# Finer interleaving of score, transpose and weighting matmuls in the cross-attention pipeline, with per-chunk waits and reordered ScalarE and VectorE steps

A Trainium2 kernel in raw Bass, reviewed for correctness before it was run.

## The reference

~~~python
import numpy as np
import jax
import jax.numpy as jnp
def _softmax(x, axis=-1):
    return jax.nn.softmax(x, axis=axis)
def _gelu(x):
    return jax.nn.gelu(x, approximate=True)
def _silu(x):
    return jax.nn.silu(x)
def _sigmoid(x):
    return jax.nn.sigmoid(x)
def _layernorm(x, axis=-1, eps=1e-05):
    m = jnp.mean(x, axis=axis, keepdims=True)
    v = jnp.var(x, axis=axis, keepdims=True)
    return (x - m) / jnp.sqrt(v + eps)
def _scatter_add(tgt, idx, src, axis=0):
    return tgt.at[idx].add(src)
def _segment_sum(src, seg, n):
    return jax.ops.segment_sum(src, seg, n)
kernel_name = 'mk_perceiver_d1_seqx_r4_ab7ae9'
def setup_inputs(seed: int=0):
    np.random.seed(seed)
    _w = jnp.asarray
    def _rec_inputs():
        import jax
        import jax.numpy as jnp
        _rk = jax.random.key(seed)
        x = -0.0003929 + 0.9999 * jax.random.normal(jax.random.fold_in(_rk, 1), (1, 128, 256), jnp.float32)
        _lenS = 128 - jax.random.randint(jax.random.fold_in(_rk, 7), (1,), 0, max(1, 128 // 4) + 1, jnp.int32)
        _lenS2 = 12544 - jax.random.randint(jax.random.fold_in(_rk, 8), (1,), 0, max(1, 12544 // 4) + 1, jnp.int32)
        _ctx_1024P = jax.random.normal(jax.random.fold_in(_rk, 11), (1, 16, 256), jnp.float32)
        _ctx_1024c = jax.random.dirichlet(jax.random.fold_in(_rk, 511), 0.3 * jnp.ones((16,), jnp.float32), (1, 12544))
        _ctx_1024t = jnp.einsum('bsk,bkd->bsd', _ctx_1024c, _ctx_1024P)
        _ctx_1024t = _ctx_1024t * jax.lax.rsqrt(jnp.mean(jnp.square(_ctx_1024t)) + 1e-12) * 0.953939
        ctx_1024 = 2.81802e-05 + 1.00001 * (_ctx_1024t + 0.3 * jax.random.normal(jax.random.fold_in(_rk, 611), (1, 12544, 256), jnp.float32))
        return (x, ctx_1024)
    x, ctx_1024 = _rec_inputs()
    def _L0_xattn_setup():
        import jax, jax.numpy as jnp
        import numpy as np
        key = jax.random.key(seed)
        k1, k2, k3, k4 = jax.random.split(key, 4)
        B, L1, L2, D = (32, 128, 128, 256)
        ix = jax.random.normal(k1, (B, L1, D), dtype=jnp.float32)
        iother = jax.random.normal(k2, (B, L2, D), dtype=jnp.float32)
        scale = 1.0 / np.sqrt(D)
        W = jax.random.uniform(k3, (D, D), dtype=jnp.float32, minval=-scale, maxval=scale)
        b = jax.random.uniform(k4, (D,), dtype=jnp.float32, minval=-scale, maxval=scale)
        return {'ix': ix, 'iother': iother, 'W': W, 'b': b}
    _L0_xattn_all = _L0_xattn_setup()
    _L0_xattn_in = {k: v for k, v in _L0_xattn_all.items() if k in ('W', 'b')}
    del _L0_xattn_all
    def _L0_attn_setup():
        import jax, jax.numpy as jnp
        import numpy as np
        D_MODEL = 256
        MAX_LEN = 512
        ORDER = 2
        BATCH = 4
        SEQ = 512
        key = jax.random.key(seed)
        k1, k2, k3, k4 = jax.random.split(key, 4)
        x = jax.random.normal(k1, (BATCH, SEQ, D_MODEL), dtype=jnp.float32)
        proj_w = jax.random.normal(k2, (D_MODEL, D_MODEL * (ORDER + 1)), dtype=jnp.float32) * D_MODEL ** (-0.5)
        proj_b = jax.random.normal(k3, (D_MODEL * (ORDER + 1),), dtype=jnp.float32) * 0.02
        filter_time = jax.random.normal(k4, (ORDER, 1, MAX_LEN, D_MODEL), dtype=jnp.float32) / MAX_LEN ** 0.5
        return {'x': x, 'proj_w': proj_w, 'proj_b': proj_b, 'filter_time': filter_time}
    _L0_attn_all = _L0_attn_setup()
    _L0_attn_in = {k: v for k, v in _L0_attn_all.items() if k in ('proj_w', 'proj_b', 'filter_time')}
    del _L0_attn_all
    def _L0_ffn_setup():
        import jax, jax.numpy as jnp
        import numpy as np
        B, N, D = (4, 1024, 256)
        E, S, F = (16, 64, 512)
        DO = 256
        EPS = 1e-05
        def _layernorm(x, g, b):
            mu = jnp.mean(x, axis=-1, keepdims=True)
            var = jnp.mean(jnp.square(x - mu), axis=-1, keepdims=True)
            return (x - mu) * jax.lax.rsqrt(var + EPS) * g + b
        key = jax.random.key(seed)
        ks = jax.random.split(key, 8)
        d = {'x': jax.random.normal(ks[0], (B, N, D), dtype=jnp.float32), 'norm_g': jnp.ones((D,), jnp.float32), 'norm_b': jnp.zeros((D,), jnp.float32), 'slot_g': jnp.ones((D,), jnp.float32), 'slot_b': jnp.zeros((D,), jnp.float32), 'scale': jnp.ones((1,), jnp.float32), 'slot_embeds': jax.random.normal(ks[1], (E, S, D), jnp.float32) / np.sqrt(D), 'Wg': jax.random.normal(ks[2], (E, D, F), jnp.float32) * np.sqrt(2.0 / (D + F)), 'bg': jnp.zeros((E, F), jnp.float32), 'Wu': jax.random.normal(ks[3], (E, D, F), jnp.float32) * np.sqrt(2.0 / (D + F)), 'bu': jnp.zeros((E, F), jnp.float32), 'Wd': jax.random.normal(ks[4], (E, F, DO), jnp.float32) * np.sqrt(2.0 / (F + DO)), 'bd': jnp.zeros((E, DO), jnp.float32)}
        return d
    _L0_ffn_all = _L0_ffn_setup()
    _L0_ffn_in = {k: v for k, v in _L0_ffn_all.items() if k in ('norm_g', 'norm_b', 'slot_g', 'slot_b', 'scale', 'slot_embeds', 'Wg', 'bg', 'Wu', 'bu', 'Wd', 'bd')}
    del _L0_ffn_all
    return {'x': x, 'ctx_1024': ctx_1024, 'L0_xattn_W': _L0_xattn_in['W'], 'L0_xattn_b': _L0_xattn_in['b'], 'L0_attn_proj_w': _L0_attn_in['proj_w'], 'L0_attn_proj_b': _L0_attn_in['proj_b'], 'L0_attn_filter_time': _L0_attn_in['filter_time'], 'L0_ffn_norm_g': _L0_ffn_in['norm_g'], 'L0_ffn_norm_b': _L0_ffn_in['norm_b'], 'L0_ffn_slot_g': _L0_ffn_in['slot_g'], 'L0_ffn_slot_b': _L0_ffn_in['slot_b'], 'L0_ffn_scale': _L0_ffn_in['scale'], 'L0_ffn_slot_embeds': _L0_ffn_in['slot_embeds'], 'L0_ffn_Wg': _L0_ffn_in['Wg'], 'L0_ffn_bg': _L0_ffn_in['bg'], 'L0_ffn_Wu': _L0_ffn_in['Wu'], 'L0_ffn_bu': _L0_ffn_in['bu'], 'L0_ffn_Wd': _L0_ffn_in['Wd'], 'L0_ffn_bd': _L0_ffn_in['bd']}
def reference(x, ctx_1024, L0_xattn_W, L0_xattn_b, L0_attn_proj_w, L0_attn_proj_b, L0_attn_filter_time, L0_ffn_norm_g, L0_ffn_norm_b, L0_ffn_slot_g, L0_ffn_slot_b, L0_ffn_scale, L0_ffn_slot_embeds, L0_ffn_Wg, L0_ffn_bg, L0_ffn_Wu, L0_ffn_bu, L0_ffn_Wd, L0_ffn_bd):
    import jax
    import jax.numpy as jnp
    def _L0_xattn_ref(ix, iother, W, b):
        import jax, jax.numpy as jnp
        import numpy as np
        ex = jnp.einsum('bld,ed->ble', ix, W) + b
        eother = jnp.einsum('bld,ed->ble', iother, W) + b
        scores = jnp.einsum('bld,bmd->blm', ex, eother)
        attn = jax.nn.softmax(scores, axis=-1)
        aligned = jnp.einsum('blm,bmd->bld', attn, iother)
        return aligned
    def _L0_attn_ref(x, proj_w, proj_b, filter_time):
        import jax, jax.numpy as jnp
        import numpy as np
        D_MODEL = 256
        MAX_LEN = 512
        ORDER = 2
        BATCH = 4
        SEQ = 512
        B, L, D = x.shape
        order, _, max_length, _ = filter_time.shape
        fft_size = 2 * max_length
        p = (jnp.einsum('bld,de->ble', x, proj_w) + proj_b).reshape(B, L, order + 1, D)
        v = p[:, :, 0, :]
        for stage in range(order):
            vf = jnp.fft.rfft(v, n=fft_size, axis=1)
            ff = jnp.fft.rfft(filter_time[stage], n=fft_size, axis=1)
            conv = jnp.fft.irfft(vf * ff, n=fft_size, axis=1)[:, :L, :]
            v = conv * p[:, :, stage + 1, :]
        return v
    def _L0_ffn_ref(x, norm_g, norm_b, slot_g, slot_b, scale, slot_embeds, Wg, bg, Wu, bu, Wd, bd):
        import jax, jax.numpy as jnp
        import numpy as np
        B, N, D = (4, 1024, 256)
        E, S, F = (16, 64, 512)
        DO = 256
        EPS = 1e-05
        def _layernorm(x, g, b):
            mu = jnp.mean(x, axis=-1, keepdims=True)
            var = jnp.mean(jnp.square(x - mu), axis=-1, keepdims=True)
            return (x - mu) * jax.lax.rsqrt(var + EPS) * g + b
        x = _layernorm(x, norm_g, norm_b)
        se = _layernorm(slot_embeds, slot_g, slot_b) * scale
        logits = jnp.einsum('bnd,esd->bnes', x, se)
        dispatch = jax.nn.softmax(logits, axis=1)
        combine = jax.nn.softmax(logits.reshape(x.shape[0], x.shape[1], -1), axis=-1)
        slots = jnp.einsum('bnd,bnes->besd', x, dispatch)
        gate = jax.nn.gelu(jnp.einsum('besd,edf->besf', slots, Wg) + bg[None, :, None, :], approximate=False)
        up = jnp.einsum('besd,edf->besf', slots, Wu) + bu[None, :, None, :]
        eout = jnp.einsum('besf,efo->beso', gate * up, Wd) + bd[None, :, None, :]
        eout = eout.reshape(eout.shape[0], -1, eout.shape[-1])
        return jnp.einsum('bns,bso->bno', combine, eout)
    x = x + _L0_xattn_ref(_layernorm(x, axis=-1), ctx_1024, L0_xattn_W, L0_xattn_b)
    x = x + _L0_attn_ref(_layernorm(x, axis=-1), L0_attn_proj_w, L0_attn_proj_b, L0_attn_filter_time)
    x = x + _L0_ffn_ref(_layernorm(x, axis=-1), L0_ffn_norm_g, L0_ffn_norm_b, L0_ffn_slot_g, L0_ffn_slot_b, L0_ffn_scale, L0_ffn_slot_embeds, L0_ffn_Wg, L0_ffn_bg, L0_ffn_Wu, L0_ffn_bu, L0_ffn_Wd, L0_ffn_bd)
    return x
_drawn_inputs = setup_inputs
def setup_inputs(seed=0):
    import zlib
    import numpy as np
    out = dict(_drawn_inputs(seed))
    spreads = {'L0_ffn_norm_g': (1.0, 0.2),
     'L0_ffn_norm_b': (0.0, 0.1),
     'L0_ffn_slot_g': (1.0, 0.2),
     'L0_ffn_slot_b': (0.0, 0.1),
     'L0_ffn_bg': (0.0, 0.1),
     'L0_ffn_bu': (0.0, 0.1),
     'L0_ffn_bd': (0.0, 0.1)}
    factors = {'L0_attn_proj_b': 24.55}
    for name, (base, spread) in spreads.items():
        noise = np.random.default_rng([zlib.crc32(name.encode()), seed]).standard_normal(out[name].shape)
        drawn = base * np.exp(spread * noise) if base else spread * noise
        out[name] = jnp.asarray(drawn.astype(out[name].dtype))
    for name, factor in factors.items():
        out[name] = (out[name] * factor).astype(out[name].dtype)
    return out
~~~

## The kernel before

This version passed the check below.

Parts that the change does not touch are left out, as marked.

~~~python
import concourse.bass as bass
from concourse import mybir
from contextlib import ExitStack
def perceiver_kernel(nc, x, ctx_in, xattn_W, proj_w, proj_b, filter_time, norm_g, norm_b,
                     scale, slot_embeds, Wg, Wu, Wd, biases, columns, tables, out):
    fp32 = mybir.dt.float32
    fp32r = mybir.dt.float32r
    ALU = mybir.AluOpType
    ACT = mybir.ActivationFunctionType
    AX = mybir.AxisListType
    P = 128
    D = x.shape[2]
    DK = D // P
    KEYS = ctx_in.shape[1]
    TILES = KEYS // P
    GT = 4
    GROUPS = -(-TILES // GT)
    LAST = GROUPS - 1
    LAST_T = TILES - LAST * GT
    RING = 4
    LOOPS = (GROUPS - 5) // RING
    FIRST = 3
    ORDER = filter_time.shape[0]
    E, SL = slot_embeds.shape[0], slot_embeds.shape[1]
    F = Wg.shape[2]
    FC = F // P
    PAIRS = E * SL // P
    SLOTS = E * SL
    WSLOTS = 6
    EARLY = 2
    BSLOTS = 3
    PIECES = ((0, 1), (1, 4), (4, 8))
    FEED = 2 * EARLY
    EPS = 1e-5
    BIG = 3.0e38
    def tiles_of(g):
        return LAST_T if g == LAST else GT
    st = ExitStack()
    with st:
        def sem(name):
            return st.enter_context(nc.semaphore(name))
        def sb(name, shape, dt=fp32, where=st):
            return where.enter_context(nc.sbuf_tensor(name, shape, dt))
        bank = [st.enter_context(nc.psum_tensor(f"bank{i}", [P, 512], fp32)) for i in range(8)]
        tab = sb("tab", [P, 5, P])
        ident, dft_c, dft_s, inv_c, inv_s = (tab[:, i, :] for i in range(5))
        x_sb = sb("x_sb", [P, D])
        x1 = sb("x1", [P, D])
# ... lines 49 to 66 left out
        O = sb("O", [P, D + 2])
# ... lines 68 to 86 left out
        att = ExitStack()
        raw = sb("raw", [P, RING, GT, D], fp32, att)
        cT_hi = sb("cT_hi", [P, 2, DK, GT * P], fp32r, att)
        cT_lo = sb("cT_lo", [P, 2, DK, GT * P], fp32r, att)
        q_hi = sb("q_hi", [P, DK, P], fp32r, att)
        q_lo = sb("q_lo", [P, DK, P], fp32r, att)
        pre = ExitStack()
        W_sb = sb("W_sb", [P, DK, D], fp32, pre)
        WT = sb("WT", [P, DK, D], fp32, pre)
# ... lines 96 to 98 left out
        prob = sb("prob", [P, 2, GT * P], fp32, att)
        pT_hi = sb("pT_hi", [P, 2, GT * P], fp32r, att)
        pT_lo = sb("pT_lo", [P, 2, GT * P], fp32r, att)
        c_hi = sb("c_hi", [P, RING, GT, D + 2], fp32r, att)
        c_lo = sb("c_lo", [P, RING, GT, D], fp32r, att)
# ... lines 104 to 129 left out
        ld_pw = sem("ld_pw")
        ld_raw = [sem(f"ld_raw{i}") for i in range(RING)]
        ld_early = sem("ld_early")
        ld_wgu = [sem(f"ld_wgu{i}") for i in range(WSLOTS)]
# ... lines 134 to 147 left out
        spec_ps, spec_rdy = sem("spec_ps"), sem("spec_rdy")
        cT_ps, cThi_rdy, cTlo_rdy = sem("cT_ps"), sem("cThi_rdy"), sem("cTlo_rdy")
        score_ps, negm_rdy = sem("score_ps"), sem("negm_rdy")
        prob_rdy, alpha_rdy = sem("prob_rdy"), sem("alpha_rdy")
        pT_ps, pThi_rdy, pTlo_rdy = sem("pT_ps"), sem("pThi_rdy"), sem("pTlo_rdy")
        chi_rdy, chi2_rdy, clo_rdy = sem("chi_rdy"), sem("chi2_rdy"), sem("clo_rdy")
        pv_ps, O_upd, one_set, l_rdy = (sem("pv_ps"), sem("O_upd"), sem("one_set"),
                                         sem("l_rdy"))
        proj_ps, v_rdy, freq_ps = sem("proj_ps"), sem("v_rdy"), sem("freq_ps")
# ... lines 157 to 168 left out
        ctx_v = ctx_in[0, :, :].rearrange("(p j) d -> p j d", p=P)
        def times(loop, static):
            return static if loop is None else loop * RING + static
        def twice(loop, static):
            return static if loop is None else loop * (2 * RING) + static
        def raw_count(loop, g):
            n = 16 * (g // RING + 1)
            return n if loop is None else loop * 16 + n
        def load_bias(eng, p):
            s = p % BSLOTS
            for a in range(2):
                eng.dma_start(bias[a * SL:(a + 1) * SL, s, :],
                              biases[2 * p + a:2 * p + a + 1, :].broadcast_to([SL, 2 * F + D])
                              ).then_inc(ld_bias[s], 16)
        def w_gu(slot, which, lo, hi):
            if slot < EARLY:
                return early_gu[:, which, 2 * slot + lo:2 * slot + hi, :, :]
            return late_gu[slot - EARLY][:, which, lo:hi, :, :]
        def w_d(slot, lo, hi):
            if slot < EARLY:
                return early_d[:, 2 * slot + lo:2 * slot + hi, :, :]
            return late_d[slot - EARLY][:, lo:hi, :, :]
        def load_hidden(eng, p):
            for i, w in enumerate((Wg, Wu)):
# ... lines 193 to 199 left out
        XH_BANK = (4, 1)
        def transpose_xh(pe, n):
            pe.wait_ge(xh_rdy, n + 1)
            for k in range(DK):
                last = nc.tensor.transpose(bank[XH_BANK[n]][:, k * P:(k + 1) * P], xh[:, k * P:(k + 1) * P], ident)
            last.then_inc(xhT_ps, 1)
        block = st.enter_context(nc.Block())
        @block.sync
        def _(sp):
            sp.dma_start(x_sb[:, :], x[0, :, :]).then_inc(ld_x, 16)
            sp.dma_start(W_sb[:, :, :], xattn_W.rearrange("(k p) d -> p k d", p=P)).then_inc(ld_W, 16)
            def load_rows(g):
                sp.dma_start(raw[:, g % RING, 0:tiles_of(g), :], ctx_v[:, g * GT:g * GT + tiles_of(g), :]
                             ).then_inc(ld_raw[g % RING], 16)
            load_rows(0)
            load_rows(1)
# ... lines 216 to 221 left out
            with sp.Fori(0, FEED) as n:
                for u in range(RING):
                    sp.wait_ge(score_ps, n * RING + (u + 1))
                    sp.wait_ge(clo_rdy, n * RING + (u + 1))
                    sp.dma_start(raw[:, u, :, :], ctx_v[:, bass.ds(n * (RING * GT) + (RING + u) * GT, GT), :]
                                 ).then_inc(ld_raw[u], 16)
                    if u < 2:
                        sp.dma_start(early_gu[:, u, bass.ds(n, 1), :, :].rearrange("p e k f -> p (e k) f"),
                                     (Wg, Wu)[u][bass.ds(n, 1), :, :].rearrange("e (k p) f -> p (e k) f", p=P)
                                     ).then_inc(ld_early, 16)
                    elif u == 2:
                        sp.dma_start(early_d[:, bass.ds(n, 1), :, :].rearrange("p e c o -> p (e c) o"),
                                     Wd[bass.ds(n, 1), :, :].rearrange("e (c p) o -> p (e c) o", p=P)
                                     ).then_inc(ld_early, 16)
            for g in range(RING * (FEED + 1), GROUPS):
                sp.wait_ge(score_ps, g - RING + 1)
                sp.wait_ge(clo_rdy, g - RING + 1)
                load_rows(g)
                if g == RING * (FEED + 1):
# ... lines 241 to 247 left out
            for p in range(BSLOTS):
                load_bias(sp, p)
            sp.wait_ge(clo_rdy, GROUPS)
            sp.wait_ge(score_ps, GROUPS)
            load_hidden(sp, EARLY)
            load_hidden(sp, EARLY + 1)
            sp.wait_ge(pv_ps, GROUPS)
            load_down(sp, EARLY)
            load_down(sp, EARLY + 1)
# ... lines 257 to 271 left out
                load_bias(sp, p)
            for p in range(WSLOTS, PAIRS):
                reload_hidden(p)
                reload_down(p)
                reload_bias(p - WSLOTS + BSLOTS)
            for p in range(PAIRS - WSLOTS + BSLOTS, PAIRS):
                reload_bias(p)
            sp.wait_ge(res_rdy, 1)
            sp.dma_start(out[0, :, :], x1[:, :]).then_inc(st_out, 16)
            sp.wait_ge(st_out, 16)
        LT_BANK = (6, 7, 0)
        DISP_BANK = (2, 3, 1)
        SLOTS_AT = (((1, 0), (1, P)), ((4, 0), (5, 0)), ((5, 0), (1, 0)))
        UP_BANK = (2, 0)
        SE_BANK = (6, 3, 2, 6)
        @block.tensor
        def _(pe):
            def keep_busy(n):
                for _ in range(n):
                    nc.tensor.transpose(bank[0][:, 0:P], ident, ident)
            pe.wait_ge(idle_set, 1)
            for _ in range(4):
                nc.tensor.matmul(bank[7][:, 0:D], O[:, 0:P], O[:, 0:D], start=True, stop=True)
            pe.wait_ge(ld_ident, 16)
            pe.wait_ge(ld_W, 16)
            for d in range(DK):
                for e in range(DK):
                    last = nc.tensor.transpose(bank[6 + d][:, e * P:(e + 1) * P],
                                               W_sb[:, e, d * P:(d + 1) * P], ident)
                last.then_inc(WT_ps, 1)
            transpose_xh(pe, 0)
            def spectrum(o):
                pe.wait_ge(ld_filt, 16)
                pe.wait_ge(ld_tab, 16)
                nc.tensor.matmul(bank[4 + o][:, 0:D], dft_s, filt[:, o, :], start=True, stop=True)
                nc.tensor.matmul(bank[4 + o][:, D:2 * D], dft_c, filt[:, o, :], start=True, stop=True
                                 ).then_inc(spec_ps, 1)
            def transpose_ctx(loop, g, slot, chunks=range(DK)):
                pe.wait_ge(ld_raw[slot], raw_count(loop, g))
                for h in chunks:
                    if loop is not None or g >= 1:
                        pe.wait_ge(cTlo_rdy, twice(loop, 2 * (g - 1) + h + 1))
                    for t in range(tiles_of(g) if loop is None else GT):
                        last = nc.tensor.transpose(bank[h][:, t * P:(t + 1) * P],
                                                   raw[:, slot, t, h * P:(h + 1) * P], ident)
                    last.then_inc(cT_ps, 1)
            def scores(loop, g, n):
                pe.wait_ge(cTlo_rdy, twice(loop, 2 * g + 2))
                if g == 0:
                    pe.wait_ge(q_rdy, 1)
                if g >= 2:
                    pe.wait_ge(negm_rdy, times(loop, g - 1))
                r = g % 2
                for h in range(DK):
                    nc.tensor.matmul(bank[2 + r][:, 0:n], q_hi[:, h, :], cT_hi[:, r, h, 0:n],
                                     start=(h == 0), stop=False)
                    nc.tensor.matmul(bank[2 + r][:, 0:n], q_hi[:, h, :], cT_lo[:, r, h, 0:n],
                                     start=False, stop=False)
                    last = nc.tensor.matmul(bank[2 + r][:, 0:n], q_lo[:, h, :], cT_hi[:, r, h, 0:n],
                                            start=False, stop=(h == DK - 1))
                last.then_inc(score_ps, 1)
            def transpose_prob(loop, g, nt):
                pe.wait_ge(prob_rdy, times(loop, g + 1))
                if g >= 2:
                    pe.wait_ge(pTlo_rdy, times(loop, g - 1))
                for t in range(nt):
                    last = nc.tensor.transpose(bank[4 + g % 2][:, t * P:(t + 1) * P],
                                               prob[:, g % 2, t * P:(t + 1) * P], ident)
                last.then_inc(pT_ps, 1)
            def weigh(loop, g, slot, nt):
                pe.wait_ge(pTlo_rdy, times(loop, g + 1))
                pe.wait_ge(clo_rdy, times(loop, g + 1))
                if g == 0:
                    pe.wait_ge(one_set, 1)
                if loop is not None or g >= 2:
                    pe.wait_ge(O_upd, times(loop, g - 1))
                r = g % 2
                for t in range(nt):
                    ph, pl = pT_hi[:, r, t * P:(t + 1) * P], pT_lo[:, r, t * P:(t + 1) * P]
                    nc.tensor.matmul(bank[6 + r][:, 0:D + 2], ph, c_hi[:, slot, t, :],
                                     start=(t == 0), stop=False)
                    nc.tensor.matmul(bank[6 + r][:, 0:D], ph, c_lo[:, slot, t, :],
                                     start=False, stop=False)
                    last = nc.tensor.matmul(bank[6 + r][:, 0:D + 2], pl, c_hi[:, slot, t, :],
                                            start=False, stop=(t == nt - 1))
                last.then_inc(pv_ps, 1)
            def step(loop, i):
                if i + 1 < GROUPS:
                    transpose_ctx(loop, i + 1, (i + 1) % RING)
                if i < GROUPS:
                    scores(loop, i, GT * P if loop is not None else tiles_of(i) * P)
                if 1 <= i <= GROUPS:
                    transpose_prob(loop, i - 1, GT if loop is not None else tiles_of(i - 1))
                if i >= 2:
                    weigh(loop, i - 2, (i - 2) % RING, GT if loop is not None else tiles_of(i - 2))
            transpose_ctx(None, 0, 0, (0,))
            pe.wait_ge(WT_rdy, DK)
            pe.wait_ge(xhT_rdy, 1)
            for e in range(DK):
                for d in range(DK):
                    last = nc.tensor.matmul(bank[(2, 5)[e]][:, 0:P], WT[:, d, e * P:(e + 1) * P],
                                            xhT[:, d, :], start=(d == 0), stop=(d == DK - 1))
                last.then_inc(exT_ps, 1)
            transpose_ctx(None, 0, 0, (1,))
            pe.wait_ge(exT_rdy, DK)
            for d in range(DK):
                for e in range(DK):
                    nc.tensor.matmul(bank[3][:, d * P:(d + 1) * P], W_sb[:, e, d * P:(d + 1) * P],
                                     exT[:, e, :], start=(e == 0), stop=(e == DK - 1))
            for e in range(DK):
                last = nc.tensor.matmul(bank[3][:, 2 * P:2 * P + 1], exT[:, e, :], col[:, 0, e:e + 1],
                                        start=(e == 0), stop=(e == DK - 1))
            last.then_inc(q_ps, 1)
            for i in range(FIRST):
                step(None, i)
            with pe.Fori(0, LOOPS) as n:
                for u in range(RING):
                    step(n, FIRST + u)
            for i in range(FIRST + RING * LOOPS, GROUPS + 2):
                step(None, i)
            pe.wait_ge(pTlo_rdy, GROUPS)
            for o in range(ORDER):
                spectrum(o)
            keep_busy(2)
            transpose_xh(pe, 1)
            keep_busy(4)
            pe.wait_ge(xhT_rdy, 2)
            pe.wait_ge(ld_pw, 32)
            def project(lo, hi, b):
                for k in range(DK):
                    last = nc.tensor.matmul(bank[b][:, 0:hi - lo], xhT[:, k, :], pw[:, k, lo:hi],
                                            start=(k == 0), stop=(k == DK - 1))
                last.then_inc(proj_ps, 1)
            def transpose_slots(n):
                k, half = n // 2, n % 2
                pe.wait_ge(se_rdy, 2 + half)
                if n == 3:
                    pe.wait_ge(seT_rdy, 1)
                for j in range(4):
                    last = nc.tensor.transpose(bank[SE_BANK[n]][:, j * P:(j + 1) * P],
                                               se[:, 4 * half + j, k * P:(k + 1) * P], ident)
                last.then_inc(seT_ps, 1)
            project(0, D, 2)
            project(D, 2 * D, 3)
            pe.wait_ge(spec_rdy, 2 * ORDER)
            for o in range(ORDER):
# ... lines 418 to 425 left out
                if o == 0:
                    project(2 * D, 3 * D, 7)
                else:
                    for n in range(4):
                        transpose_slots(n)
                    keep_busy(6)
            pe.wait_ge(z_rdy, 1)
            for k in range(DK):
                last = nc.tensor.transpose(bank[(7, 1)[k]][:, k * P:(k + 1) * P], xh[:, k * P:(k + 1) * P], ident)
            last.then_inc(zT_ps, 1)
            keep_busy(4)
# ... lines 437 to 444 left out
            def transpose_logits(n):
                lo, hi = PIECES[n]
                pe.wait_ge(L_rdy, n + 1)
                for c in range(lo, hi):
                    last = nc.tensor.transpose(bank[LT_BANK[n]][:, (c - lo) * P:(c - lo + 1) * P],
                                               comb[:, c * P:(c + 1) * P], ident)
                last.then_inc(LT_ps, 1)
            def transpose_dispatch(n):
                lo, hi = PIECES[n]
                pe.wait_ge(dT_rdy, n + 1)
                for c in range(lo, hi):
                    last = nc.tensor.transpose(bank[DISP_BANK[n]][:, (c - lo) * P:(c - lo + 1) * P],
                                               dT[:, c, :], ident)
                last.then_inc(disp_ps, 1)
            def gather(n):
# ... lines 460 to 466 left out
            def combine_transpose(half):
# ... lines 468 to 470 left out
                for j in range(4):
                    c = 4 * half + j
                    last = nc.tensor.transpose(bank[5][:, j * P:(j + 1) * P], comb[:, c * P:(c + 1) * P], ident)
                last.then_inc(combT_ps, 1)
            logits(0)
# ... lines 476 to 483 left out
            def hidden_of(p, which, b, done):
                s = p % WSLOTS
                if p < EARLY:
                    pe.wait_ge(ld_early, 16 * 3 * FEED)
                else:
                    pe.wait_ge(ld_wgu[s], 32)
                for k in range(DK):
# ... lines 491 to 508 left out
            def hidden_transpose(p):
# ... lines 510 to 512 left out
                for c in range(FC):
                    last = nc.tensor.transpose(bank[3][:, c * P:(c + 1) * P], hid[:, c * P:(c + 1) * P], ident)
                last.then_inc(hidT_ps, 1)
            def mix_of(p):
# ... lines 517 to 554 left out
        def _(act):
            act.dma_start(ident, tables[:, 0, :]).then_inc(ld_ident, 16)
            act.dma_start(col[:, :, :], columns).then_inc(ld_col, 16)
            act.dma_start(scale_b[:, :], scale.rearrange("(a n) -> a n", a=1).broadcast_to([P, 1])
# ... lines 559 to 561 left out
            for h in range(DK):
                act.wait_ge(cT_ps, h + 1)
                nc.scalar.activation(cT_hi[:, 0, h, :], bank[h][:, :], ACT.Copy).then_inc(cThi_rdy, 1)
                if h == 0:
                    act.wait_ge(ld_col, 16)
# ... lines 567 to 569 left out
            act.wait_ge(q_ps, 1)
            nc.scalar.activation(q_hi[:, :, :].rearrange("p k q -> p (k q)"), bank[3][:, 0:D], ACT.Copy,
                                 scale=-1.0).then_inc(qhi_rdy, 1)
            def spectrum(o):
                act.wait_ge(spec_ps, o + 1)
                nc.scalar.activation(spec[:, o, 0:2, :].rearrange("p a d -> p (a d)"), bank[4 + o][:, :], ACT.Copy
                                     ).then_inc(spec_rdy, 1)
                nc.scalar.activation(spec[:, o, 2, :], bank[4 + o][:, 0:D], ACT.Copy, scale=-1.0
                                     ).then_inc(spec_rdy, 1)
            def ctx_hi(loop, g, n):
                for h in range(DK):
                    act.wait_ge(cT_ps, twice(loop, 2 * g + h + 1))
                    if g >= 2:
                        act.wait_ge(score_ps, times(loop, g - 1))
                    nc.scalar.activation(cT_hi[:, g % 2, h, 0:n], bank[h][:, 0:n], ACT.Copy
                                         ).then_inc(cThi_rdy, 1)
            def rows_hi(loop, g, slot, nt):
                act.wait_ge(ld_raw[slot], raw_count(loop, g))
                if loop is not None or g >= RING:
                    act.wait_ge(pv_ps, times(loop, g - RING + 1))
                nc.scalar.activation(c_hi[:, slot, nt // 2:nt, 0:D], raw[:, slot, nt // 2:nt, :], ACT.Copy
                                     ).then_inc(chi2_rdy, 1)
            def prob_hi(loop, g, n):
                act.wait_ge(pT_ps, times(loop, g + 1))
                if g >= 2:
                    act.wait_ge(pv_ps, times(loop, g - 1))
                nc.scalar.activation(pT_hi[:, g % 2, 0:n], bank[4 + g % 2][:, 0:n], ACT.Copy
                                     ).then_inc(pThi_rdy, 1)
            def exps(loop, g, n):
                act.wait_ge(negm_rdy, times(loop, g + 1))
                if g >= 2:
                    act.wait_ge(pT_ps, times(loop, g - 1))
                nc.scalar.activation(prob[:, g % 2, 0:n], nsc[:, g % 2, 0:n], ACT.Exp, scale=-1.0,
                                     bias=negm[:, g % RING:g % RING + 1]).then_inc(prob_rdy, 1)
                nc.scalar.activation(alpha[:, g % RING:g % RING + 1],
                                     negm[:, (g - 1) % RING:(g - 1) % RING + 1], ACT.Exp, scale=-1.0,
                                     bias=negm[:, g % RING:g % RING + 1]).then_inc(alpha_rdy, 1)
            def step(loop, i):
                full = loop is not None
                if i + 1 < GROUPS:
                    ctx_hi(loop, i + 1, (GT if full else tiles_of(i + 1)) * P)
                    rows_hi(loop, i + 1, (i + 1) % RING, GT if full else tiles_of(i + 1))
                if 1 <= i <= GROUPS:
                    prob_hi(loop, i - 1, (GT if full else tiles_of(i - 1)) * P)
                if i < GROUPS:
                    exps(loop, i, (GT if full else tiles_of(i)) * P)
            rows_hi(None, 0, 0, GT)
            ctx_hi(None, 1, GT * P)
            rows_hi(None, 1, 1, GT)
            ctx_hi(None, 2, GT * P)
            exps(None, 0, GT * P)
            rows_hi(None, 2, 2, GT)
            prob_hi(None, 0, GT * P)
            exps(None, 1, GT * P)
            for i in range(2, FIRST):
                step(None, i)
            with act.Fori(0, LOOPS) as n:
                for u in range(RING):
                    step(n, FIRST + u)
            for i in range(FIRST + RING * LOOPS, GROUPS + 1):
                step(None, i)
            for o in range(ORDER):
                spectrum(o)
            act.wait_ge(gs_rdy, 1)
            for n in range(4):
                act.wait_ge(seT_ps, n + 1)
                k, half = n // 2, n % 2
                nc.scalar.activation(seT[:, k, half * 512:(half + 1) * 512], bank[SE_BANK[n]][:, :],
                                     ACT.Identity, scale=col[:, 1, k:k + 1], bias=col[:, 2, k:k + 1]
                                     ).then_inc(seT_rdy, 1)
            act.wait_ge(zT_ps, 1)
            k = 1
            nc.scalar.activation(xnT[:, k, :], bank[1][:, k * P:(k + 1) * P], ACT.Identity,
                                 scale=col[:, 3, k:k + 1], bias=col[:, 4, k:k + 1]).then_inc(xnT_rdy, 1)
            def copy_logits(n):
                lo, hi = PIECES[n]
                act.wait_ge(L_ps, n + 1)
                act.wait_ge(L_rdy, n)
                nc.scalar.activation(comb[:, lo * P:hi * P], bank[3 + n][:, 0:(hi - lo) * P], ACT.Copy
                                     ).then_inc(L_rdy, 1)
            def exp_dispatch(n):
                lo, hi = PIECES[n]
                act.wait_ge(cmax_rdy, n + 1)
                for c in range(lo, hi):
# ... lines 654 to 693 left out
        def _(pool):
# ... lines 695 to 700 left out
            power(0, rstd[:, 0:1], mv[:, 1:2], 1)
            def split_ctx(loop, g, slot, nt):
                pool.wait_ge(ld_raw[slot], raw_count(loop, g))
                if loop is not None or g >= RING:
                    pool.wait_ge(pv_ps, times(loop, g - RING + 1))
                nc.gpsimd.tensor_tensor(c_hi[:, slot, 0:nt // 2, 0:D], raw[:, slot, 0:nt // 2, :],
                                        zero[:, 0:1].unsqueeze(2).broadcast_to([P, nt // 2, D]), ALU.add
                                        ).then_inc(chi_rdy, 1)
                pool.wait_ge(chi_rdy, times(loop, g + 1))
                pool.wait_ge(chi2_rdy, times(loop, g + 1))
                nc.gpsimd.tensor_tensor(c_lo[:, slot, 0:nt, :], raw[:, slot, 0:nt, :],
                                        c_hi[:, slot, 0:nt, 0:D].bitcast(fp32), ALU.subtract
                                        ).then_inc(clo_rdy, 1)
            for g in range(RING):
                split_ctx(None, g, g, GT)
# ... lines 716 to 723 left out
        def _(dve):
# ... lines 725 to 738 left out
            nc.vector.memset(O[:, :], 0.0).then_inc(idle_set, 1)
            nc.vector.memset(negm[:, RING - 1:RING], BIG)
            nc.vector.memset(c_hi[:, :, :, D:D + 2].bitcast(fp32), 1.0).then_inc(one_set, 1)
            dve.wait_ge(ld_x, 16)
            norm(0, x_sb[:, :], xh[:, :], xh_rdy)
            dve.wait_ge(WT_ps, 2)
            nc.vector.tensor_copy(WT[:, 1, :], bank[7][:, 0:D]).then_inc(WT_rdy, 1)
            dve.wait_ge(xhT_ps, 1)
            nc.vector.tensor_copy(xhT[:, :, :].rearrange("p k t -> p (k t)"), bank[XH_BANK[0]][:, 0:D]).then_inc(xhT_rdy, 1)
            dve.wait_ge(ld_col, 16)
            dve.wait_ge(exT_ps, 1)
            nc.vector.tensor_scalar(exT[:, 0, :], bank[2][:, 0:P], col[:, 0, 0:1], None, ALU.add
                                    ).then_inc(exT_rdy, 1)
            dve.wait_ge(ld_scale, 16)
            for i in (1, 2):
                last = nc.vector.tensor_scalar(col[:, i, :], col[:, i, :], scale_b[:, 0:1], None, ALU.mult)
            last.then_inc(gs_rdy, 1)
            def slot_stats(loop, j):
                if loop is None:
                    if j == 0:
                        dve.wait_ge(ld_se, 16)
                    nc.vector.bn_stats(se_stat[:, j, :], se[:, j, :]).then_inc(stat_rdy, 1)
                else:
                    nc.vector.bn_stats(se_stat[:, bass.ds(loop + j, 1), :].rearrange("p j s -> p (j s)"),
                                       se[:, bass.ds(loop + j, 1), :].rearrange("p j d -> p (j d)")
                                       ).then_inc(stat_rdy, 1)
            def slot_variance():
                dve.wait_ge(stat_rdy, PAIRS)
                for j in range(PAIRS):
                    last = nc.vector.bn_aggr(se_mv[:, j, :], se_stat[:, j, :])
                link(last)
                nc.vector.tensor_scalar(se_mv[:, :, 1], se_mv[:, :, 1], EPS, None, ALU.add).then_inc(var_rdy, 1)
            def slot_norm(lo, hi):
                for j in range(lo, hi):
                    last = nc.vector.tensor_scalar(se[:, j, :], se[:, j, :], se_mv[:, j, 0:1],
                                                   se_rstd[:, j:j + 1], ALU.subtract, ALU.mult)
                last.then_inc(se_rdy, 1)
            def ctx_lo(loop, g, n):
                for h in range(DK):
                    dve.wait_ge(cThi_rdy, twice(loop, 2 * g + h + 1))
                    nc.vector.tensor_tensor(cT_lo[:, g % 2, h, 0:n], bank[h][:, 0:n],
                                            cT_hi[:, g % 2, h, 0:n].bitcast(fp32), ALU.subtract
                                            ).then_inc(cTlo_rdy, 1)
            def running_max(loop, g, n):
                r = g % RING
                dve.wait_ge(score_ps, times(loop, g + 1))
                if g >= 1:
                    dve.wait_ge(negm_rdy, times(loop, g))
                if g >= 2:
                    dve.wait_ge(prob_rdy, times(loop, g - 1))
                nc.vector.tensor_scalar(nsc[:, g % 2, 0:n], bank[2 + g % 2][:, 0:n], s0[:, 0:1],
                                        negm[:, (g - 1) % RING:(g - 1) % RING + 1], ALU.subtract, ALU.min,
                                        accum_out=negm[:, r:r + 1]).then_inc(negm_rdy, 1)
            def prob_lo(loop, g, n):
                dve.wait_ge(pThi_rdy, times(loop, g + 1))
                nc.vector.tensor_tensor(pT_lo[:, g % 2, 0:n], bank[4 + g % 2][:, 0:n],
                                        pT_hi[:, g % 2, 0:n].bitcast(fp32), ALU.subtract).then_inc(pTlo_rdy, 1)
            def update_output(loop, g, ones=2):
                r = g % RING
                dve.wait_ge(alpha_rdy, times(loop, g + 1))
                dve.wait_ge(pv_ps, times(loop, g + 1))
                if g >= 1:
                    dve.wait_ge(O_upd, times(loop, g))
                nc.vector.scalar_tensor_tensor(out=O[:, 0:D + ones], in0=O[:, 0:D + ones],
                                               scalar=alpha[:, r:r + 1],
                                               in1=bank[6 + g % 2][:, 0:D + ones], op0=ALU.mult, op1=ALU.add
                                               ).then_inc(O_upd, 1)
            def step(loop, i):
                full = loop is not None
                if i + 1 < GROUPS:
                    ctx_lo(loop, i + 1, (GT if full else tiles_of(i + 1)) * P)
                if i < GROUPS:
                    running_max(loop, i, (GT if full else tiles_of(i)) * P)
                if 1 <= i <= GROUPS:
                    prob_lo(loop, i - 1, (GT if full else tiles_of(i - 1)) * P)
                if i >= 2:
                    if i - 2 < LAST - 1:
                        update_output(loop, i - 2)
            ctx_lo(None, 0, GT * P)
            dve.wait_ge(qhi_rdy, 1)
            nc.vector.scalar_tensor_tensor(out=q_lo[:, :, :].rearrange("p k q -> p (k q)"), in0=bank[3][:, 0:D],
                                           scalar=-1.0,
                                           in1=q_hi[:, :, :].rearrange("p k q -> p (k q)").bitcast(fp32),
                                           op0=ALU.mult, op1=ALU.subtract).then_inc(q_rdy, 1)
            nc.vector.tensor_copy(s0[:, :], bank[3][:, 2 * P:2 * P + 1]).then_inc(s0_rdy, 1)
            dve.wait_ge(s0_rdy, 1)
            for i in range(FIRST):
                step(None, i)
                slot_stats(None, i)
            with dve.Fori(0, LOOPS) as n:
                for u in range(RING):
                    step(n, FIRST + u)
                    if u == 0:
                        slot_stats(n, FIRST)
            for i in range(FIRST + RING * LOOPS, GROUPS + 2):
                step(None, i)
            r = LAST % RING
            update_output(None, LAST - 1)
            dve.wait_ge(O_upd, LAST)
            dve.wait_ge(alpha_rdy, GROUPS)
            dve.wait_ge(pv_ps, GROUPS)
            nc.vector.scalar_tensor_tensor(out=lsum[:, :], in0=O[:, D:D + 1], scalar=alpha[:, r:r + 1],
                                           in1=bank[6 + LAST % 2][:, D:D + 1], op0=ALU.mult, op1=ALU.add
                                           ).then_inc(l_rdy, 1)
            dve.wait_ge(l_rdy, 1)
            nc.vector.reciprocal(linv[:, :], lsum[:, :]).then_inc(l_rdy, 1)
            update_output(None, LAST, 0)
            dve.wait_ge(O_upd, GROUPS)
            dve.wait_ge(l_rdy, 2)
            link(nc.vector.scalar_tensor_tensor(out=x1[:, :], in0=O[:, 0:D], scalar=linv[:, 0:1], in1=x_sb[:, :],
                                                op0=ALU.mult, op1=ALU.add))
# ... lines 850 to 858 left out
            for o in range(ORDER):
# ... lines 860 to 868 left out
                if o + 1 < ORDER:
# ... lines 870 to 872 left out
                    link(nc.vector.tensor_tensor(p_sb[:, 2 * D:3 * D], bank[7][:, 0:D], pb[:, 2 * D:3 * D],
                                                 ALU.add))
                else:
                    link(nc.vector.tensor_tensor(xn[:, :], bank[5][:, 0:D], p_sb[:, (o + 1) * D:(o + 2) * D],
                                                 ALU.mult))
# ... lines 878 to 909 left out
            def copy_slots(n):
                lo, hi = PIECES[n]
                b, at = SLOTS_AT[n][0]
                if n == 0:
                    dve.wait_ge(slots_ps, 2)
                    nc.vector.tensor_copy(slotsT[:, :, lo * P:hi * P],
                                          bank[b][:, 0:DK * P].rearrange("p (k s) -> p k s", k=DK)
                                          ).then_inc(slots_rdy, 1)
                else:
                    dve.wait_ge(slots_ps, 2 * n + 1)
                    nc.vector.tensor_copy(slotsT[:, 0, lo * P:hi * P], bank[b][:, at:at + (hi - lo) * P]
# ... lines 921 to 975 left out
def spectrum_tables(np, n):
    t = np.arange(n)[:, None]
    w = 2.0 * np.pi * (np.arange(n)[None, :] + 0.5) / (2 * n)
    c, s = np.cos(t * w), np.sin(t * w)
    return np.stack([np.eye(n), c, s, c.T / n, s.T / n], axis=1).astype(np.float32)
_INS = ['x', 'ctx_1024', 'L0_xattn_W', 'L0_attn_proj_w', 'L0_attn_proj_b', 'L0_attn_filter_time',
        'L0_ffn_norm_g', 'L0_ffn_norm_b', 'L0_ffn_scale', 'L0_ffn_slot_embeds', 'L0_ffn_Wg', 'L0_ffn_Wu', 'L0_ffn_Wd']
def kernel(**inputs):
# ... lines 984 to 989 left out
    def add(name, a):
        arrays[name] = a
        args.append(nc.dram_tensor(name, a.shape, _mybir.dt.from_np(a.dtype), kind="ExternalInput").ap())
# ... lines 993 to 999 left out
    args.append(nc.dram_tensor("out_0_dram", (1, 128, 256), _mybir.dt.from_np(_np.dtype("float32")),
                               kind="ExternalOutput").ap())
    perceiver_kernel(nc, *args)
    return _run(nc, [arrays], core_ids=[0]).results[0]["out_0_dram"]
~~~

## The change

The attention loop over context groups keeps TensorE waiting on whole-group handoffs. The change cuts each PE stage into single matmuls or transposes and weaves them together, so score matmuls alternate with the next group's context transposes, and weighting alternates with probability transposes. Scores start on the high part of a chunk as soon as ScalarE has written it, and wait for the low part only at the matmul that reads it. ScalarE moves its row copy to the end of its step, and VectorE computes the running maximum between the two low-part chunks.

~~~diff
--- before.py
+++ after.py
@@ -305,75 +305,99 @@
                 pe.wait_ge(ld_tab, 16)
                 nc.tensor.matmul(bank[4 + o][:, 0:D], dft_s, filt[:, o, :], start=True, stop=True)
                 nc.tensor.matmul(bank[4 + o][:, D:2 * D], dft_c, filt[:, o, :], start=True, stop=True
                                  ).then_inc(spec_ps, 1)
-            def transpose_ctx(loop, g, slot, chunks=range(DK)):
-                pe.wait_ge(ld_raw[slot], raw_count(loop, g))
-                for h in chunks:
-                    if loop is not None or g >= 1:
-                        pe.wait_ge(cTlo_rdy, twice(loop, 2 * (g - 1) + h + 1))
-                    for t in range(tiles_of(g) if loop is None else GT):
-                        last = nc.tensor.transpose(bank[h][:, t * P:(t + 1) * P],
-                                                   raw[:, slot, t, h * P:(h + 1) * P], ident)
-                    last.then_inc(cT_ps, 1)
-            def scores(loop, g, n):
-                pe.wait_ge(cTlo_rdy, twice(loop, 2 * g + 2))
-                if g == 0:
+            def transpose_ctx(loop, g, j):
+                h, t = j // GT, j % GT
+                nt = GT if loop is not None else tiles_of(g)
+                if j == 0:
+                    pe.wait_ge(ld_raw[g % RING], raw_count(loop, g))
+                if t == 0 and (loop is not None or g >= 1):
+                    pe.wait_ge(cTlo_rdy, twice(loop, 2 * (g - 1) + h + 1))
+                if t < nt:
+                    last = nc.tensor.transpose(bank[h][:, t * P:(t + 1) * P],
+                                               raw[:, g % RING, t, h * P:(h + 1) * P], ident)
+                    if t == nt - 1:
+                        last.then_inc(cT_ps, 1)
+            def score(loop, g, j):
+                n = (GT if loop is not None else tiles_of(g)) * P
+                h, r = j // 3, g % 2
+                if j == 0 and g >= 2:
+                    pe.wait_ge(negm_rdy, times(loop, g - 1))
+                if j == 0 and g == 0:
                     pe.wait_ge(q_rdy, 1)
-                if g >= 2:
-                    pe.wait_ge(negm_rdy, times(loop, g - 1))
-                r = g % 2
-                for h in range(DK):
+                if j % 3 == 0:
+                    pe.wait_ge(cThi_rdy, twice(loop, 2 * g + h + 1))
                     nc.tensor.matmul(bank[2 + r][:, 0:n], q_hi[:, h, :], cT_hi[:, r, h, 0:n],
                                      start=(h == 0), stop=False)
-                    nc.tensor.matmul(bank[2 + r][:, 0:n], q_hi[:, h, :], cT_lo[:, r, h, 0:n],
+                elif j % 3 == 1:
+                    nc.tensor.matmul(bank[2 + r][:, 0:n], q_lo[:, h, :], cT_hi[:, r, h, 0:n],
                                      start=False, stop=False)
-                    last = nc.tensor.matmul(bank[2 + r][:, 0:n], q_lo[:, h, :], cT_hi[:, r, h, 0:n],
+                else:
+                    pe.wait_ge(cTlo_rdy, twice(loop, 2 * g + h + 1))
+                    last = nc.tensor.matmul(bank[2 + r][:, 0:n], q_hi[:, h, :], cT_lo[:, r, h, 0:n],
                                             start=False, stop=(h == DK - 1))
-                last.then_inc(score_ps, 1)
-            def transpose_prob(loop, g, nt):
-                pe.wait_ge(prob_rdy, times(loop, g + 1))
-                if g >= 2:
-                    pe.wait_ge(pTlo_rdy, times(loop, g - 1))
-                for t in range(nt):
+                    if h == DK - 1:
+                        last.then_inc(score_ps, 1)
+            def transpose_prob(loop, g, t):
+                nt = GT if loop is not None else tiles_of(g)
+                if t == 0:
+                    pe.wait_ge(prob_rdy, times(loop, g + 1))
+                    if g >= 2:
+                        pe.wait_ge(pTlo_rdy, times(loop, g - 1))
+                if t < nt:
                     last = nc.tensor.transpose(bank[4 + g % 2][:, t * P:(t + 1) * P],
                                                prob[:, g % 2, t * P:(t + 1) * P], ident)
-                last.then_inc(pT_ps, 1)
-            def weigh(loop, g, slot, nt):
-                pe.wait_ge(pTlo_rdy, times(loop, g + 1))
-                pe.wait_ge(clo_rdy, times(loop, g + 1))
-                if g == 0:
-                    pe.wait_ge(one_set, 1)
-                if loop is not None or g >= 2:
-                    pe.wait_ge(O_upd, times(loop, g - 1))
-                r = g % 2
-                for t in range(nt):
-                    ph, pl = pT_hi[:, r, t * P:(t + 1) * P], pT_lo[:, r, t * P:(t + 1) * P]
+                    if t == nt - 1:
+                        last.then_inc(pT_ps, 1)
+            def weigh(loop, g, j):
+                nt = GT if loop is not None else tiles_of(g)
+                t, r, slot = j // 3, g % 2, g % RING
+                if t >= nt:
+                    return
+                if j == 0:
+                    pe.wait_ge(pTlo_rdy, times(loop, g + 1))
+                    pe.wait_ge(clo_rdy, times(loop, g + 1))
+                    if g == 0:
+                        pe.wait_ge(one_set, 1)
+                    if loop is not None or g >= 2:
+                        pe.wait_ge(O_upd, times(loop, g - 1))
+                ph, pl = pT_hi[:, r, t * P:(t + 1) * P], pT_lo[:, r, t * P:(t + 1) * P]
+                if j % 3 == 0:
                     nc.tensor.matmul(bank[6 + r][:, 0:D + 2], ph, c_hi[:, slot, t, :],
                                      start=(t == 0), stop=False)
+                elif j % 3 == 1:
                     nc.tensor.matmul(bank[6 + r][:, 0:D], ph, c_lo[:, slot, t, :],
                                      start=False, stop=False)
+                else:
                     last = nc.tensor.matmul(bank[6 + r][:, 0:D + 2], pl, c_hi[:, slot, t, :],
                                             start=False, stop=(t == nt - 1))
-                last.then_inc(pv_ps, 1)
+                    if t == nt - 1:
+                        last.then_inc(pv_ps, 1)
             def step(loop, i):
-                if i + 1 < GROUPS:
-                    transpose_ctx(loop, i + 1, (i + 1) % RING)
-                if i < GROUPS:
-                    scores(loop, i, GT * P if loop is not None else tiles_of(i) * P)
-                if 1 <= i <= GROUPS:
-                    transpose_prob(loop, i - 1, GT if loop is not None else tiles_of(i - 1))
-                if i >= 2:
-                    weigh(loop, i - 2, (i - 2) % RING, GT if loop is not None else tiles_of(i - 2))
-            transpose_ctx(None, 0, 0, (0,))
+                for j in range(6):
+                    if i < GROUPS:
+                        score(loop, i, j)
+                    if i + 1 < GROUPS:
+                        transpose_ctx(loop, i + 1, j)
+                for j in range(12):
+                    if i >= 2:
+                        weigh(loop, i - 2, j)
+                    if j < 2 and i + 1 < GROUPS:
+                        transpose_ctx(loop, i + 1, 6 + j)
+                    if 2 <= j < 6 and 1 <= i <= GROUPS:
+                        transpose_prob(loop, i - 1, j - 2)
+            for j in range(GT):
+                transpose_ctx(None, 0, j)
             pe.wait_ge(WT_rdy, DK)
             pe.wait_ge(xhT_rdy, 1)
             for e in range(DK):
                 for d in range(DK):
                     last = nc.tensor.matmul(bank[(2, 5)[e]][:, 0:P], WT[:, d, e * P:(e + 1) * P],
                                             xhT[:, d, :], start=(d == 0), stop=(d == DK - 1))
                 last.then_inc(exT_ps, 1)
-            transpose_ctx(None, 0, 0, (1,))
+            for j in range(GT, 2 * GT):
+                transpose_ctx(None, 0, j)
             pe.wait_ge(exT_rdy, DK)
             for d in range(DK):
                 for e in range(DK):
                     nc.tensor.matmul(bank[3][:, d * P:(d + 1) * P], W_sb[:, e, d * P:(d + 1) * P],
@@ -607,13 +631,14 @@
             def step(loop, i):
                 full = loop is not None
                 if i + 1 < GROUPS:
                     ctx_hi(loop, i + 1, (GT if full else tiles_of(i + 1)) * P)
-                    rows_hi(loop, i + 1, (i + 1) % RING, GT if full else tiles_of(i + 1))
                 if 1 <= i <= GROUPS:
                     prob_hi(loop, i - 1, (GT if full else tiles_of(i - 1)) * P)
                 if i < GROUPS:
                     exps(loop, i, (GT if full else tiles_of(i)) * P)
+                if i + 1 < GROUPS:
+                    rows_hi(loop, i + 1, (i + 1) % RING, GT if full else tiles_of(i + 1))
             rows_hi(None, 0, 0, GT)
             ctx_hi(None, 1, GT * P)
             rows_hi(None, 1, 1, GT)
             ctx_hi(None, 2, GT * P)
@@ -772,10 +797,10 @@
                 for j in range(lo, hi):
                     last = nc.vector.tensor_scalar(se[:, j, :], se[:, j, :], se_mv[:, j, 0:1],
                                                    se_rstd[:, j:j + 1], ALU.subtract, ALU.mult)
                 last.then_inc(se_rdy, 1)
-            def ctx_lo(loop, g, n):
-                for h in range(DK):
+            def ctx_lo(loop, g, n, chunks=range(DK)):
+                for h in chunks:
                     dve.wait_ge(cThi_rdy, twice(loop, 2 * g + h + 1))
                     nc.vector.tensor_tensor(cT_lo[:, g % 2, h, 0:n], bank[h][:, 0:n],
                                             cT_hi[:, g % 2, h, 0:n].bitcast(fp32), ALU.subtract
                                             ).then_inc(cTlo_rdy, 1)
@@ -805,11 +830,13 @@
                                                ).then_inc(O_upd, 1)
             def step(loop, i):
                 full = loop is not None
                 if i + 1 < GROUPS:
-                    ctx_lo(loop, i + 1, (GT if full else tiles_of(i + 1)) * P)
+                    ctx_lo(loop, i + 1, (GT if full else tiles_of(i + 1)) * P, (0,))
                 if i < GROUPS:
                     running_max(loop, i, (GT if full else tiles_of(i)) * P)
+                if i + 1 < GROUPS:
+                    ctx_lo(loop, i + 1, (GT if full else tiles_of(i + 1)) * P, (1,))
                 if 1 <= i <= GROUPS:
                     prob_lo(loop, i - 1, (GT if full else tiles_of(i - 1)) * P)
                 if i >= 2:
                     if i - 2 < LAST - 1:
~~~

## The check

The check is the build for the chip, then a run in the instruction-level simulator with its race detector on. The run must end, and the outputs must be finite and agree with the reference within bounds. The ways it can end:

A. it passes
B. a data race: two accesses to the same memory (SBUF, PSUM or DRAM) that nothing orders, a PSUM bank conflict among them
C. a semaphore race: a wait that different increments can meet, or an increment or clear that is not ordered with a wait and can change what the wait sees
D. deadlock or hang: instructions wait on each other for ever, whether the build finds the cycle, the simulator stops, or the run times out
E. NaN or inf turns up in an output or on the way
F. wrong values: finite, but they differ from the reference by more than the check allows
G. a read of memory that was never written or still holds another tile's data, or an access out of bounds
H. the build refuses the kernel: no space, an operand or instruction that the hardware rules do not allow, or a check of the builder such as low-precision accumulation
I. the chip stops the program with an error

## The review, before the run

Constants: TILES = 98, GROUPS = 25, LAST_T = 2, LOOPS = 5. Static steps are 0–2 and 23–26, and the loop covers 3–22.

**Counts.**
- `cT_ps` rises at t = nt-1 of each chunk, so twice per group. Group 24 (nt = 2) increments at j = 1 and j = 5.
- `score_ps` rises once per group at j = 5. `pT_ps` and `pv_ps` rise once per group, and for group 24 at t = 1 and j = 5.
- `cThi_rdy`, now also waited on by PE, is incremented only by ScalarE, in order.

**Deadlock.**
- PE step i needs `cThi_rdy`/`cTlo_rdy` up to 2i+2, `pTlo_rdy` >= i-1 and `prob_rdy` >= i. All come from step i-1 of the other engines.
- `ctx_hi(2)` precedes `exps(0)` on ScalarE. PE issues `transpose_ctx(2, 7)` before `transpose_prob(0, 0)`, so that order holds.
- `rows_hi(i+1)` after `exps(i)` delays `clo_rdy` but closes no cycle, because `weigh(i-2)` needs only `rows_hi(i-2)`.

**Banks 0 and 1.** The wait on `cTlo_rdy` at t = 0 covers both readers of the previous group's chunk. Safe.

**cT_hi and cT_lo.** `ctx_hi(g)` waits `score_ps` >= g-1. `ctx_lo(g)` inherits that through `cThi_rdy`. Safe.

**raw ring.** `score_ps` and `clo_rdy` still cover the PE, ScalarE and GpSimd readers. Safe.

**Banks 4–7.** The `pTlo_rdy` and `O_upd` waits are kept at the first piece. The open accumulation groups sit in different banks from the interleaved transposes. Safe.

**c_hi.** PE still reaches `chi2_rdy` through `clo_rdy`. Safe.

**Numerics.** Only the order of the three score products changes.

**Banks 2 and 3: least trust.** For g >= 2, `negm_rdy` >= g-1 protects the bank. Group 0 uses bank 2, whose `exT` read is covered by `exT_rdy`. Group 1 uses bank 3 and has neither wait.

Bank 3 earlier held the projected query in columns 0:256 and the bias score in column 256. VectorE reads it twice. `q_lo` signals `q_rdy`; afterwards `nc.vector.tensor_copy(s0[:, :], bank[3][:, 2 * P:2 * P + 1]).then_inc(s0_rdy, 1)` signals only `s0_rdy`. PE's `q_rdy` wait therefore covers `q_lo` but not the later copy.

In the old code, `scores` for group 1 began with `cTlo_rdy` >= 4. VectorE runs `ctx_lo(1)` after `dve.wait_ge(s0_rdy, 1)`, so that wait also ordered the `s0` read before the overwrite.

In the new code, `score(1, 0)` waits only `cThi_rdy` >= 3, then writes `bank[2 + r][:, 0:n]`, which is bank 3 columns 0:512, with start set. Searching for another path:
- PE's step 0 waits on `cTlo_rdy` reach only 1 and 2. Those are group 0 chunks, issued before `q_lo`.
- ScalarE's `ctx_hi(1)` waits only `cT_ps` >= 3 and 4. The ScalarE work between `q_hi` and it waits only on a load.
- ScalarE first hears from VectorE after `s0` in `exps(0)`, which comes after `ctx_hi(1)` and `ctx_hi(2)`.
- The first PE wait that implies `s0` is `cTlo_rdy` >= 3 in `transpose_ctx(2, 0)`, issued just after `score(1, 0)`.

So a VectorE read of bank 3 column 256 and a PE write of the same column have no ordering edge. The Trainium skill's PSUM page says engines sharing a bank and quadrant must be kept apart by semaphores.

In time the copy is tiny, and six wide matmuls, eight transposes and a ScalarE copy lie between. Values would probably be right, and a detector that looked only at actual overlap would miss it. The existing same-engine waits (`s0_rdy`, `O_upd`, `l_rdy`) suggest ordering itself is checked. A PE wait on `s0_rdy` before group 1's scores would close the gap.

Chances: A 0.18, B 0.74, C 0.02, D 0.02, E 0.005, F 0.015, G 0.005, H 0.01, I 0.005.

Forecast: B

## The result

The version failed with a data race.

~~~text
PsumBankConflict: PSUM bank conflict (core 0): PE WRITE(bank3) and the earlier DVE READ(bank3) both use PSUM bank 3, partitions 0-31, and nothing orders them: the earlier instruction is DVE instruction #16 and engine PE is only synchronized with DVE instructions through #15. Two engines may not access one 2048-byte PSUM bank within the same 32-partition quadrant at the same time, reads included and whether or not their bytes overlap (here partitions 0-127 on DVE and 0-127 on PE): the bank is one single-ported RAM per partition and the hardware does not arbitrate. On trn2 the NEFF runs to completion and NRT reports TRAINIUM_NC_ERROR_TYPE_PSUM_COLLISION (NRT_EXEC_COMPLETED_WITH_ERR, code 1004), a colliding read can return corrupted data and a colliding Activation or DVE write is mostly dropped; measured for every pairing of a PE write, an Activation read or write and a DVE read or write in one block, clean across quadrants and across banks. Order the two with a semaphore wait, or put them on different banks. (neuron-cc's scheduler fences such pairs, in a pass concourse does not run; Tile serializes the accesses to each PSUM bank.)
Prior Instruction I-1429 : DVE TensorCopy out=[dt.float32@s0_set:[[1, 128], [1, 1]]] in=[dt.float32@bank3_set+256:[[512, 128], [1, 1]]]  update:S[s0_rdy]++1
Current Instruction I-268 :  PE Matmult wait:S[cThi_rdy]>=3 out=[dt.float32@bank3_set:[[512, 128], [1, 512]]] in=[dt.float32r@cT_hi_set+1024:[[2048, 128], [1, 512]], dt.float32r@q_hi_set:[[256, 128], [1, 128]]] start_tensor_calc=True stop_tensor_calc=False tile_size=(128, 128) tile_position=(0, 0) 
~~~

## The repair

A later version passed the same check. Against the failing version:

~~~diff
--- before.py
+++ after.py
@@ -319,18 +319,20 @@
                     if t == nt - 1:
                         last.then_inc(cT_ps, 1)
             def score(loop, g, j):
                 n = (GT if loop is not None else tiles_of(g)) * P
                 h, r = j // 3, g % 2
                 if j == 0 and g >= 2:
                     pe.wait_ge(negm_rdy, times(loop, g - 1))
                 if j == 0 and g == 0:
                     pe.wait_ge(q_rdy, 1)
+                if j == 0 and loop is None and g == 1:
+                    pe.wait_ge(s0_rdy, 1)
                 if j % 3 == 0:
                     pe.wait_ge(cThi_rdy, twice(loop, 2 * g + h + 1))
                     nc.tensor.matmul(bank[2 + r][:, 0:n], q_hi[:, h, :], cT_hi[:, r, h, 0:n],
                                      start=(h == 0), stop=False)
                 elif j % 3 == 1:
                     nc.tensor.matmul(bank[2 + r][:, 0:n], q_lo[:, h, :], cT_hi[:, r, h, 0:n],
                                      start=False, stop=False)
                 else:
                     pe.wait_ge(cTlo_rdy, twice(loop, 2 * g + h + 1))
~~~

## Why

**The two accesses.** VectorE reads bank 3 twice during setup. The `q_lo` instruction reads columns 0:256 and signals `q_rdy`. The next instruction, `nc.vector.tensor_copy(s0[:, :], bank[3][:, 2 * P:2 * P + 1]).then_inc(s0_rdy, 1)`, reads column 256 and signals only `s0_rdy`. It is the tool's prior instruction: input `bank3_set+256`, update `S[s0_rdy]++1`.

The current instruction is the first score matmul of group 1. Its wait, `cThi_rdy` >= 3, is `twice(None, 2 * 1 + 0 + 1)`. Its `cT_hi` offset of 1024 is r = 1, h = 0, since one r holds 2 * 512 elements. It writes `bank[2 + r]`, bank 3, columns 0:512.

**The lost order.** In the old code, `scores` opened with `pe.wait_ge(cTlo_rdy, twice(loop, 2 * g + 2))`, which is 4 for group 1. VectorE makes increments 1 and 2 in `ctx_lo(None, 0, GT * P)`, before `q_lo`. It makes 3 and 4 in step 0, after `dve.wait_ge(s0_rdy, 1)`. A wait meant for `cT_lo` therefore also proved that the `s0` read was done.

The old step 1 also issued all of `transpose_ctx` for group 2, with its waits for 3 and 4, ahead of `scores` for group 1.

The change waits for the high part first and moves the `cTlo_rdy` wait to the matmul that reads the low part (j % 3 == 2). It also puts `score(1, 0)` ahead of `transpose_ctx(2, 0)`. Before `score(1, 0)`, the latest VectorE work that PE knows of is this:
- `cTlo_rdy` reached 1 and 2, both before `q_lo`.
- `q_rdy` reached 1, which is `q_lo`.

The `cThi_rdy` path adds nothing. `ctx_hi(1)` waits only on `cT_ps`, and ScalarE first waits on later VectorE work in `exps(0)`, behind `ctx_hi(2)`. The first PE wait that implies the `s0` copy is `cTlo_rdy` >= 3 in `transpose_ctx(2, 0)`, one call after `score(1, 0)`.

The message agrees: PE is synchronized with VectorE "only ... through #15", and the copy is #16. `q_lo` stands directly in front of the copy, so it is #15.

Groups 2 and up wait on `negm_rdy`, and group 0 writes bank 2. Only group 1 was uncovered.

**The repair.** These two lines remove the fault:

`if j == 0 and loop is None and g == 1:`
`pe.wait_ge(s0_rdy, 1)`

The semaphore is raised by the copy's own completion, so the wait orders the read before the bank is overwritten. It is a cure and does not merely quiet the check. Group 1 falls in the static step 1, so the condition meets it exactly once. The later score matmuls into bank 3 follow on the same engine. No cycle arises: no wait stands between `q_lo` and the copy on VectorE, and PE already waits for `q_lo` in step 0.

The repair changes nothing else. The interleaving in `step`, the split of `ctx_lo`, the moved `rows_hi` and the reordered score products all stay and pass, so the check finds no fault in them once this wait is there.

**Not settled.** The runs do not show whether the two instructions overlapped in simulated time, or what outputs the failing version would have given had the check not stopped it. The message reports missing order, not a wrong value.

## On a chip

It could do harm: the Trainium skill's PSUM page says that two engines on one bank and quadrant are not arbitrated, that the run ends with status 1004 and that a colliding read mostly returns wrong data. That needs real overlap in time, and here six score matmuls, eight transposes and a ScalarE copy lie between `q_rdy` and the write, so the collision may seldom or never occur. Only the lack of an ordering edge is shown; no chip run is.

## The review in hindsight

The review was right in both letter and place. The deciding step was to follow bank 3 back to its use before the loop and to notice two VectorE readers with two different semaphores: "PE's `q_rdy` wait therefore covers `q_lo` but not the later copy." It then asked what had protected group 1 before, and found that the removed `cTlo_rdy` >= 4 carried the order by way of `dve.wait_ge(s0_rdy, 1)`.

The search for another path was worked with numbers and ended at `cTlo_rdy` >= 3 in `transpose_ctx(2, 0)`, just after the write. The tool's "through #15" confirms it. The lines left out of ScalarE's setup could not have hidden an edge, since they precede `q_hi`, which the `s0` copy itself waits for.

The review allowed that a detector looking only at overlap might miss the race. The message shows that ordering is what is checked. The proposed fix, a PE wait on `s0_rdy` before group 1's scores, is the one that later passed. It left out one thing: the old step 1 also issued group 2's context transposes, with their waits for `cTlo_rdy` 3 and 4, ahead of group 1's scores, so the new order of calls took part in losing the edge.

## What to carry to other kernels

When a wait is weakened, split or moved later, or work is moved ahead of it, list everything it ordered through the other engine's program order, not only the buffer it is named for. Give the first trips of a pipeline their own check: steady-state waits guarded by a condition such as `g >= 2` are absent on those trips, and a PSUM bank that setup code used before the loop may be left uncovered. When one bank has several readers, check that the next writer is ordered after every one of them, on each engine, even if a read is a single column.
